# Graph network: three summing layers, edge attention, layer norms

A Trainium2 kernel in raw Bass, and a series of changes to it. Each change is traced through the code, then its result is given.

The kernel splits 12500 nodes into 98 chunks of 128 and walks them in 25 blocks of up to four chunks, while the 200000 edges are handled in 1664 tiles that each pair a row of 128 edges with a window of 128 nodes. For the first three edge sums GpSimd gathers feature rows into 16 slots, TensorE multiplies them by one-hot matrices into PSUM, and VectorE adds each tile's sum into its window of `agg`. Between the sums, block loops run the dense layers, a first normalisation with `bn_stats` and `bn_aggr`, and the projections read from PSUM banks 4 to 7 by ScalarE and VectorE. The attention pass forms exponentials and their sums per node, reweights the edges through `weights_of`, sums again, and a closing loop normalises the result. Orders between engines come from hand-placed semaphores, and so do those within an engine beyond its queue order; `own` counts VectorE instructions that VectorE itself waits for.

## The inputs

The reference program's inputs, by name, type and shape:

~~~text
x: float32 [12500, 128]
src: int32 [200000]
dst: int32 [200000]
L0_gnn_W1: float32 [3, 128, 128]
L0_gnn_b1: float32 [3, 128]
L0_gnn_W2: float32 [3, 128, 128]
L0_gnn_b2: float32 [3, 128]
L0_gnn_eps: float32 [3]
L1_gnn_w: float32 [256, 128]
L1_gnn_a: float32 [128, 1]
~~~

## The kernel

This version passes the check below. Parts that the changes do not touch are left out, as marked.

~~~python
from contextlib import ExitStack
import numpy as np
import concourse.bass as bass
from concourse import mybir
from concourse.alu_op_type import AluOpType as ALU
f32 = mybir.dt.float32
bf16 = mybir.dt.bfloat16
i32 = mybir.dt.int32
i16 = mybir.dt.int16
ACT = mybir.ActivationFunctionType
AX = mybir.AxisListType.X
PE_E, DVE_E, SP_E = mybir.EngineType.PE, mybir.EngineType.DVE, mybir.EngineType.SP
P = 128
D = 128
N = 12500
E = 200000
LAYERS = 3
C = 4
W = C * P
CHUNKS = -(-N // P)
NPAD = CHUNKS * P
BLOCKS = -(-CHUNKS // C)
LAST = BLOCKS - 1
C_LAST = CHUNKS - LAST * C
N_LAST = N - (CHUNKS - 1) * P
WINS = CHUNKS
ROWS = -(-E // P)
TPI = 16
HALF = TPI // 2
FULL = ROWS // TPI
LEFT = ROWS - FULL * TPI
HALVES = 2 * (FULL + 1)
T = -(-(ROWS + WINS - 1) // TPI) * TPI
TURNS = T // TPI
GROUPS = T // HALF
SPARE = T - (ROWS + WINS - 1)
ARRIVALS = ROWS + SPARE
RG = -(-T // P)
QROWS = RG * P
QPAD = QROWS * P
QUAD = 4
QUADS = TPI // QUAD
PAIRS = TPI // 2
BANKS = 4
PW = D + 1
ROW = PW + D
WINDOW = 2048
NEG_SLOPE = 0.2
LN_EPS = 1e-5
EP = 125
EC = E // EP
PP, PC = 112, 116
HI = CHUNKS
LAYER_A, LAYER_B = LAYERS, LAYERS + 1
# ... lines 55 to 57 left out
    def __init__(self, eng, sem):
        self.eng, self.sem, self.base, self.k, self.outer = eng, sem, 0, 0, []
    def add(self, ins):
        ins.then_inc(self.sem, 1)
        self.k += 1
    def wait(self):
        self.eng.wait_ge(self.sem, self.base + self.k)
    def enter(self, turn, per_turn):
        self.outer.append((self.base, self.k, per_turn))
        self.base, self.k = self.base + self.k + turn * per_turn, 0
    def leave(self, turns):
        base, k, per_turn = self.outer.pop()
        assert self.k == per_turn, f"a turn adds {self.k}, not {per_turn}"
        self.base, self.k = base, k + turns * per_turn
def gnn(nc, x, src, dst, w1, b1, w2, b2, eps, w, a, out):
    ctx = ExitStack()
    with ctx:
        def sb(name, shape, dt):
            return ctx.enter_context(nc.sbuf_tensor(name, shape, dt))
        def sem(name):
            return ctx.enter_context(nc.semaphore(name))
        def sems(name, n):
            return [sem(f"{name}{i}") for i in range(n)]
        ds = bass.ds
        edge_src = nc.dram_tensor("edge_src", (QROWS, P), i32).ap()
        edge_dst = nc.dram_tensor("edge_dst", (QROWS, P), i32).ap()
        rel_rows = nc.dram_tensor("rel_rows", (QROWS, P), i16).ap()
        lo_rows = nc.dram_tensor("lo_rows", (QROWS, P), i16).ap()
        tile_info = nc.dram_tensor("tile_info", (2 * RG, P), i32).ap()
        table_g = nc.dram_tensor("table_g", (NPAD, D), f32).ap()
        table_p = nc.dram_tensor("table_p", (NPAD, ROW), f32).ap()
        x1_of = nc.dram_tensor("x1_of", (QROWS, P, D), f32).ap()
# ... lines 90 to 92 left out
        def per_tile(at, dt=f32):
            return big[:, at:at + QROWS].bitcast(dt).rearrange("p (r e) -> p r e", r=RG)
        def per_tile16(at):
            return big[:, at:at + QROWS // 2].bitcast(i16).rearrange("p (r e) -> p r e", r=RG)
# ... lines 97 to 105 left out
        assert 15 * QROWS // 2 <= CHUNKS * PW
        given_src = big[0:EP, 0:EC].bitcast(i32)
        given_dst = big[0:EP, EC:2 * EC + 1].bitcast(i32)
        given_bi = big[0:EP, 2 * EC + 1:3 * EC + 2].bitcast(i32)
        given_b = big[0:EP, 3 * EC + 2:4 * EC + 3]
        given_down = big[0:EP, 4 * EC + 3:5 * EC + 3]
        pad_at = 5 * EC + 3
        pad_src = big[0:PP, pad_at:pad_at + PC].bitcast(i32)
        pad_dst = big[0:PP, pad_at + PC:pad_at + 2 * PC].bitcast(i32)
        iota_i = big[:, pad_at + 2 * PC:pad_at + 2 * PC + P].bitcast(i32)
        assert pad_at + 2 * PC + P <= CHUNKS * PW
        hi_t = big[:, 0:T]
        lo_row = big[:, T:T + HALF * P].bitcast(i16).rearrange("p (s e) -> p s e", s=2)
        lo_hot = big[:, T + HALF * P:T + 2 * HALF * P].bitcast(bf16).rearrange("p (s e) -> p s e", s=2)
        misc = T + 2 * HALF * P
        chosen = big[:, misc:misc + HALF * HI].rearrange("p (j h) -> p j h", j=HALF)
        rden = big[:, misc + HALF * HI:misc + (HALF + 1) * HI]
        rden_at = misc + (HALF + 1) * HI
        rden_3 = big[:, rden_at:rden_at + 3 * HI // 2].bitcast(bf16).rearrange("p (k h) -> p k h", k=3)
        turn_at = rden_at + 3 * HI // 2
        rden_e = big[:, turn_at:turn_at + TPI]
        weight = big[:, turn_at + TPI:turn_at + 2 * TPI]
        rel_now = big[:, turn_at + 2 * TPI:turn_at + 3 * TPI]
        src_r = sb("src_r", [P, QROWS], i32)
        src_t = sb("src_t", [P, T], i32)
        rel_t = sb("rel_t", [P, T], f32)
        exp_t = sb("exp_t", [P, TPI + T], f32)
        rows = sb("rows", [P, TPI * ROW], f32)
        slots = rows[:, :].rearrange("p (t f) -> p t f", t=TPI)
        hot = sb("hot", [P, HALF, P], f32)
        idx_now = sb("idx_now", [P, TPI], i32)
        tile_row = sb("tile_row", [1, QROWS], i32)
        need_row = sb("need_row", [1, QROWS // HALF], i32)
        work = sb("work", [P, 13 * W + 3 * C * ROW], f32)
        z_t = work[:, 0:2 * W].rearrange("p (s w) -> p s w", s=2)
        g_rows = work[:, 2 * W:4 * W].rearrange("p (s c d) -> p s c d", s=2, c=C)
        hid = work[:, 4 * W:6 * W].rearrange("p (s w) -> p s w", s=2)
        y = work[:, 6 * W:8 * W].rearrange("p (s c d) -> p s c d", s=2, c=C)
        x_in = work[:, 8 * W:11 * W].rearrange("p (s c d) -> p s c d", s=3, c=C)
        x1_t = work[:, 11 * W:13 * W].rearrange("p (s w) -> p s w", s=2)
        p_rows = work[:, 13 * W:13 * W + 3 * C * ROW].rearrange("p (s c f) -> p s c f", s=3, c=C)
        norm = work[:, 13 * W:16 * W].rearrange("p (s c d) -> p s c d", s=3, c=C)
        hot_t = work[:, 0:QUADS * W].rearrange("p (q e) -> p q e", q=QUADS)
        rel_row = work[:, 4 * W:4 * W + HALF * P].bitcast(i16).rearrange("p (h e) -> p h e", h=2)
        pos = work[:, 6 * W:6 * W + BANKS * 2 * P].rearrange("p (s k d) -> p s k d", s=BANKS, k=2)
        den_hot = work[:, 8 * W:8 * W + 8 * 2 * P].rearrange("p (s h n) -> p s h n", s=8, h=2)
        stats = sb("stats", [P, 2, C, 6], f32)
        mean_var = sb("mean_var", [P, 3, C, 2], f32)
        std = sb("std", [P, 3, C], f32)
        ln_eps = sb("ln_eps", [P, 1], f32)
        rstd = sb("rstd", [P, 3, C], f32)
        shift = sb("shift", [P, 3, C], f32)
        ident = sb("ident", [P, P], f32)
        zeros = sb("zeros", [P, P], bf16)
        iota_f = sb("iota_f", [P, P], f32)
        node_i = sb("node_i", [P, 1], i32)
        node_c = sb("node_c", [P, 1], f32)
        steps_down = sb("steps_down", [P, 1], f32)
        unordered = sb("unordered", [1, 1], i32)
        edge_place = sb("edge_place", [P, 1], f32)
        edge_place_i = sb("edge_place_i", [P, 1], i32)
        edge_now = sb("edge_now", [P, 2], i32)
        taken = [0]
        def piece(n):
            taken[0] += n
            assert taken[0] <= 13 * W + 3 * C * ROW
            return work[:, taken[0] - n:taken[0]]
# ... lines 173 to 219 left out
        psum = ctx.enter_context(nc.psum_tensor("psum", [P, 8, W], f32))
# ... lines 221 to 315 left out
        CONSTS = 10
        WEIGHTS = 10
        DEN_TILES_PE = [(), (), range(0, 3), range(3, 6), range(6, 9), range(9, 12), range(12, 14), range(14, TPI)]
        DEN_TILES_DVE = [range(0, 4), range(4, 8), range(8, 11), range(11, 14), range(14, TPI), (), (), ()]
        USED = HALF
        def stand_alone(eng):
            eng.sem_inc(passed, 1)
        def load_tiles(first, engine):
            _, values = nc.values_load_multi_w_load_instructions(
                tile_row[0:1, ds(first, HALF)], engines=(engine,), min_val=0, max_val=(WINS - 1) * WINDOW + T - WINS,
                skip_runtime_bounds_check_because="a tile's window and row, by their making")
            return list(values)
        def window_of(tile):
            return (tile >> (WINDOW.bit_length() - 1)).with_bounds(max_val=WINS - 1)
        def row_of(tile):
            return tile & (WINDOW - 1)
        def slot_of(tile):
            return tile & (TPI - 1)
        def n_chunks(b):
            return C_LAST if b == LAST else C
        def agg_chunk(c):
            return agg[:, c * D:(c + 1) * D]
        def agg_block(b):
            return agg[:, b * W:b * W + n_chunks(b) * D]
        def by_chunk(ap, n):
            return ap.rearrange("p (c d) -> p c d", c=n)
        def x_rows(ap, b):
            if b != LAST:
                return [(slice(0, P), slice(0, C), ap[b * W:(b + 1) * W, :].rearrange("(c p) d -> p c d", p=P))]
            n0 = LAST * W
            n1 = n0 + (C_LAST - 1) * P
            return [(slice(0, P), slice(0, C_LAST - 1), ap[n0:n1, :].rearrange("(c p) d -> p c d", p=P)),
                    (slice(0, N_LAST), slice(C_LAST - 1, C_LAST), ap[n1:N, :].rearrange("(c p) d -> p c d", c=1))]
        def table_block(table, b):
            n = n_chunks(b)
            return table[b * W:b * W + n * P, :].rearrange("(c p) f -> p c f", p=P)
        def uses(b, k):
            return b // k
        def x_parts(b):
            return 2 if b == LAST else 1
        def gathers(no, j, turn):
            laps = FULL + 1 if j < LEFT else FULL
            return 16 * (no * laps + turn + 1)
        def flip(eng, bank, rows_in, n):
            for c in range(n):
                ins = eng.transpose(bank[:, c * P:(c + 1) * P], rows_in(c), ident[:, :])
            return ins
        block = ctx.enter_context(nc.Block())
        @block.sync
        def _(sp):
# ... lines 366 to 391 left out
            def stage_half(h, half):
                sp.dma_start(idx_now[:, h * HALF:(h + 1) * HALF], src_r[:, ds(half * HALF, HALF)]).then_inc(staged[h], 16)
            def free_half(no, h, turn):
                half = 2 * turn + h
                need = sp.value_load(need_row[0:1, ds(half, 1)], min_val=HALF, max_val=T)
                if no == LAYER_A:
                    sp.wait_ge(kept[h], 32 * (turn + 1))
                    stand_alone(sp)
                sp.wait_ge(rows_used, USED + no * T + need)
                sp.sem_inc(free, 1)
            def relay_quad(no, q, turn, n):
                for j in range(q * QUAD, q * QUAD + n):
                    sp.wait_ge(row_in[j], gathers(no, j, turn))
                    sp.sem_inc(arrived, 1)
                if no == LAYER_A:
                    sp.dma_start(x1_of[ds(turn * TPI + q * QUAD, n), :, :].rearrange("r e d -> e r d"),
                                 slots[:, q * QUAD:q * QUAD + n, PW:ROW]).then_inc(kept[q // 2], 16)
            def begin(no):
                sp.wait_ge(rows_used, USED + no * T)
                for h in range(2):
                    stage_half(h, h)
                    sp.sem_inc(free, 1)
            def relay(no):
                with sp.Fori(0, FULL) as i:
                    for h in range(2):
                        for q in range(2 * h, 2 * h + 2):
                            relay_quad(no, q, i, QUAD)
                        stage_half(h, 2 * i + h + 2)
                        free_half(no, h, i)
                for q in range(-(-LEFT // QUAD)):
                    relay_quad(no, q, FULL, min(QUAD, LEFT - q * QUAD))
                sp.sem_inc(arrived, SPARE)
            def store_g(stage_no, b):
                s = b % 2
                sp.wait_ge(g_rows_done, stage_no * BLOCKS + b + 1)
                sp.dma_start(table_block(table_g, b), g_rows[:, s, 0:n_chunks(b), :]).then_inc(table_out[s], 16)
            def load_x(b):
                for p, c, rows_of_x in x_rows(x, b):
                    sp.dma_start(x_in[p, b % 3, c, :], rows_of_x).then_inc(x_loaded[b % 3], 16)
# ... lines 431 to 449 left out
            for k in range(BLOCKS + 2):
                if k + 3 < BLOCKS:
                    sp.wait_ge(y_done, k + 1)
                    load_x(k + 3)
                if k >= 2:
                    b = k - 2
                    sp.wait_ge(p_taken, b + 1)
                    sp.dma_start(table_block(table_p, b), p_rows[:, b % 3, 0:n_chunks(b), :]).then_inc(p_stored[b % 3], 16)
            begin(LAYER_A)
            relay(LAYER_A)
            for h in range(2):
                sp.wait_ge(kept[h], 32 * FULL + 16 * (2 if h == 0 else -(-(LEFT - HALF) // QUAD)))
            sp.wait_ge(rows_used, USED + LAYER_B * T)
            def load_quad(q, turn, n):
                sp.dma_start(slots[:, q * QUAD:q * QUAD + n, 0:D],
                             x1_of[ds(turn * TPI + q * QUAD, n), :, :].rearrange("r e d -> e r d")).then_inc(x1_in[q], 16)
            for q in range(QUADS):
                load_quad(q, 0, QUAD)
            def stream_turn(turn, last):
                for h in range(2):
# ... lines 470 to 472 left out
                    need = sp.value_load(need_row[0:1, ds(2 * turn + h, 1)], min_val=HALF, max_val=T)
                    sp.wait_ge(rows_used, USED + LAYER_B * T + need)
                    stand_alone(sp)
                    for q in range(2 * h, 2 * h + 2):
# ... lines 477 to 493 left out
        def _(pool):
# ... lines 495 to 522 left out
            def gather_edges(table, to, landed):
                for r in range(RG):
                    pool.indirect_dma_start(out=to[:, r, :], out_offset=None, in_=table,
                                            in_offset=bass.IndirectOffsetOnAxis(ap=row_i[:, r:r + 1], axis=0)) \
                        .then_inc(landed, 16)
            pool.wait_ge(pairs_ready, 1)
            gather_edges(edge_dst, g_dst, dst_in)
            def gather_half(no, turn, h, table, wide, n):
                pool.wait_ge(staged[h], 16 * (no * (FULL + 1) + turn + 1))
                pool.wait_ge(free, no * HALVES + 2 * turn + h + 1)
                stand_alone(pool)
                for j in range(h * HALF, h * HALF + n):
                    pool.indirect_dma_start(out=slots[:, j, 0:wide], out_offset=None, in_=table,
                                            in_offset=bass.IndirectOffsetOnAxis(ap=idx_now[:, j:j + 1], axis=0)) \
                        .then_inc(row_in[j], 16)
            def gather_rows(no, table, wide):
                with pool.Fori(0, FULL) as i:
                    for h in range(2):
                        gather_half(no, i, h, table, wide, HALF)
                gather_half(no, FULL, 0, table, wide, HALF)
                gather_half(no, FULL, 1, table, wide, LEFT - HALF)
# ... lines 544 to 565 left out
            def weigh_half(turn, h):
                pool.wait_ge(weight_ready, 2 * turn + h + 1)
                pool.wait_ge(rel_kept, 2 * turn + h + 1)
                for j in range(HALF):
                    t = h * HALF + j
                    pool.wait_ge(rows_used, LAYER_B * T + turn * TPI + t + 1)
                    stand_alone(pool)
                    pool.tensor_scalar(hot[:, j, :], iota_f[:, :], rel_now[:, t:t + 1], weight[:, t:t + 1],
                                       ALU.is_equal, ALU.mult).then_inc(hot_w_ready, 1)
# ... lines 575 to 578 left out
        def _(act):
# ... lines 580 to 584 left out
            def row_of(of, l):
                return of[l, :].rearrange("(o d) -> o d", o=1).to_broadcast([P, D])
# ... lines 587 to 595 left out
            X_PARTS, PART = 4, -(-(CHUNKS - 1) // 4)
# ... lines 597 to 606 left out
            for k in range(X_PARTS):
                c0, c1 = k * PART, CHUNKS if k == X_PARTS - 1 else (k + 1) * PART
                act.activation(agg[:, c0 * D:c1 * D], agg[:, c0 * D:c1 * D], ACT.Copy, scale=eps1[:, 0:1]).then_inc(agg_scaled, 1)
            act.wait_ge(w21_done, LAYERS - 1)
            for l in range(LAYERS - 1):
                act.activation(w21[:, l, :], ps[6][:, l * D:(l + 1) * D], ACT.Copy)
                act.activation(b21[:, l, :], ps[7][:, l * D:(l + 1) * D], ACT.Copy).then_inc(w21_taken, 1)
            def take_z(k):
                act.wait_ge(z_flipped, k + 1)
                if k >= 2:
                    act.wait_ge(up_done, k - 1)
                n = n_chunks(k)
                act.activation(z_t[:, k % 2, 0:n * P], ps[k % 2][:, 0:n * P], ACT.Copy).then_inc(z_taken, 1)
            def relu(stage_no, k, bank, ready, bias):
                act.wait_ge(ready, stage_no * BLOCKS + k + 1)
                if k >= 2:
                    act.wait_ge(down_done, stage_no * BLOCKS + k - 1)
                n = n_chunks(k)
                if bias:
                    ins = act.activation(hid[:, k % 2, 0:n * P], bank[:, 0:n * P], ACT.Relu, bias=b1_s[:, :])
                else:
                    ins = act.activation(hid[:, k % 2, 0:n * P], bank[:, 0:n * P], ACT.Relu)
                ins.then_inc(hid_done, 1)
            def deviation(m, s, n):
                act.wait_ge(var_ready, m + 1)
                act.activation(std[:, s, 0:n], mean_var[:, s, 0:n, 1], ACT.Sqrt, bias=ln_eps[:, :]).then_inc(std_ready, 1)
            for k in range(BLOCKS + 1):
                if k < BLOCKS:
# ... lines 635 to 639 left out
            for k in range(BLOCKS + 2):
# ... lines 641 to 651 left out
                if k >= 2:
                    act.wait_ge(pq_done, b + 1)
                    act.activation(p_rows[:, b % 3, 0:n, 0:PW], psum[:, 4:4 + n, 0:PW], ACT.Copy).then_inc(p_taken, 1)
            act.sem_inc(pos_ready, BANKS)
            def load_rel(h, turn):
                act.dma_start(rel_row[:, h, :], rel_rows[ds(turn * TPI + h * HALF, HALF), :]
                              .rearrange("(o g) e -> o (g e)", o=1).to_broadcast([P, HALF * P])).then_inc(rel_in[h], 16)
            def exponentials(i):
                act.wait_ge(masked, i + 1)
                act.activation(exp_now[:, :], masked_s[:, :], ACT.Exp).then_inc(exp_ready, 1)
                act.wait_ge(exp_ready, i + 1)
                act.activation(exp_t[:, ds(i * TPI, TPI)], exp_now[:, :], ACT.Copy).then_inc(exp_kept, 1)
            def score_turn(i, last):
                exponentials(i)
                for j in range(PAIRS):
                    if not last and j % (PAIRS // 2) == 1:
                        h = j // (PAIRS // 2)
                        act.wait_ge(hot_t_ready, i * QUADS + 2 * h + 2)
                        load_rel(h, i + 1)
                    act.wait_ge(rows_used, USED + LAYER_A * T + i * TPI + 2 * j + 2)
                    act.wait_ge(score_ready, i * PAIRS + j + 1)
                    act.activation(pos[:, j % BANKS, :, :], by_chunk(ps[j % BANKS][:, 0:2 * PW], 2)[:, :, 0:D],
                                   ACT.Relu).then_inc(pos_ready, 1)
# ... lines 675 to 681 left out
            act.wait_ge(lo_out, 16)
            act.wait_ge(rows_used, USED + LAYER_B * T)
            def load_lo(s, group):
                act.dma_start(lo_row[:, s, :], lo_rows[ds(group * HALF, HALF), :]
                              .rearrange("(o g) e -> o (g e)", o=1).to_broadcast([P, HALF * P])).then_inc(lo_in[s], 16)
            def prepare(turn, h, more):
                group = 2 * turn + h
                if more:
                    act.wait_ge(lo_hot_ready, 2 * (group + 1))
                    load_lo(h, group + 2)
                act.wait_ge(hot_w_ready, HALF * (group + 1))
                act.activation(rel_now[:, h * HALF:(h + 1) * HALF], rel_t[:, ds(turn * TPI + h * HALF, HALF)],
                               ACT.Copy).then_inc(rel_kept, 1)
# ... lines 695 to 716 left out
        def _(pe):
# ... lines 718 to 742 left out
            for l in range(LAYERS - 1):
                pe.wait_ge(w2_taken, l + 1)
                pe.matmul(ps[6][:, l * D:(l + 1) * D], w2_flat[:, l, :], w1_next[:, l, :], start=True, stop=True)
                pe.matmul(ps[7][:, l * D:(l + 1) * D], b2_wide[:, l, :], w1_next[:, l, :], start=True,
                          stop=True).then_inc(w21_done, 1)
            def flip_edges(no, of):
                for q in range(QUADS):
                    m = no * QUADS + q
                    if m >= BANKS:
                        pe.wait_ge(g_taken, m - BANKS + 1)
                    for r in range(4 * q, min(4 * q + 4, RG)):
                        ins = pe.transpose(ps[m % BANKS][:, (r - 4 * q) * P:(r - 4 * q + 1) * P], of[:, r, :], ident[:, :])
                    ins.then_inc(g_flipped, 1)
# ... lines 756 to 760 left out
            pe.wait_ge(info_in, 32)
            def wait_row(no, tile):
                pe.wait_ge(arrived, row_of(tile) + (no * ARRIVALS + 1))
            def rows_of(tile, wide):
                return rows[:, ds(slot_of(tile) * ROW, wide)]
            def sum_tiles(no, done, hots, hot0, per_hot):
                with pe.Fori(0, GROUPS) as g:
                    tiles = load_tiles(g * HALF, PE_E)
                    for j in range(HALF):
                        pe.wait_ge(bank_free, done + g * HALF + j + 1)
                        if j % per_hot == 0:
                            pe.wait_ge(hots, hot0 + g * (HALF // per_hot) + j // per_hot + 1)
                        wait_row(no, tiles[j])
                        pe.matmul(ps[j][:, 0:D], hot[:, j, :], rows_of(tiles[j], D), start=True, stop=True).then_inc(rows_used, 1)
                pe.wait_ge(bank_free, USED + done + T)
            def flip_z(stage_no, k, bank):
                n = n_chunks(k)
                flip(pe, bank, lambda c: agg_chunk(k * C + c), n).then_inc(z_flipped, 1)
            def down(stage_no, k, bank, weight):
                n = n_chunks(k)
                pe.wait_ge(hid_done, stage_no * BLOCKS + k + 1)
                for c in range(n):
                    ins = pe.matmul(bank[:, c * D:(c + 1) * D], hid[:, k % 2, c * P:(c + 1) * P], weight, start=True, stop=True)
                ins.then_inc(down_done, 1)
            sum_tiles(0, 0, hot_ready, 0, QUAD)
            pe.wait_ge(w21_taken, LAYERS - 1)
            for k in range(BLOCKS + 2):
                if k < BLOCKS:
# ... lines 789 to 820 left out
            for k in range(BLOCKS + 2):
# ... lines 822 to 825 left out
                if k >= 2:
# ... lines 827 to 829 left out
                    if b >= 1:
                        pe.wait_ge(x1_taken, b)
                    flip(pe, ps[2], lambda c: p_rows[:, b % 3, c, PW:ROW], n).then_inc(x1_flipped, 1)
                if k < BLOCKS:
                    if k >= 2:
                        pe.wait_ge(y_done, k - 1)
                    down(2, k, ps[1 + 2 * (k % 2)], w2_s[:, :])
                if k >= 2:
# ... lines 838 to 840 left out
                    if b >= 1:
                        pe.wait_ge(p_taken, b)
                        pe.wait_ge(q_taken, b)
                    for c in range(n):
                        ins = pe.matmul(ps[4 + c][:, 0:2 * PW], x1_t[:, b % 2, c * P:(c + 1) * P], w_pq[:, :], start=True, stop=True)
                    ins.then_inc(pq_done, 1)
            pe.wait_ge(p_taken, BLOCKS)
            pe.wait_ge(q_taken, BLOCKS)
            def add_den(t, n):
                pe.wait_ge(den_hot_ready, n + 1)
                pe.matmul(den_ps, den_hot[:, t % 8, 1, :], den_hot[:, t % 8, 0, 0:HI],
                          start=False, stop=False).then_inc(den_added, 1)
            pe.matmul(den_ps, zeros[:, :], zeros[:, 0:HI], start=True, stop=False)
            with pe.Fori(0, TURNS) as i:
                for h in range(2):
                    tiles = load_tiles(i * TPI + h * HALF, PE_E)
                    for j in range(h * PAIRS // 2, (h + 1) * PAIRS // 2):
# ... lines 858 to 860 left out
                        for k in range(2):
# ... lines 862 to 864 left out
                            pe.matmul(sums, hot_t[:, t // QUAD, (t % QUAD) * P:(t % QUAD + 1) * P],
                                      q_rows[:, ds(window_of(tile) * PW, PW)], start=True, stop=False)
                            wait_row(LAYER_A, tile)
                            pe.matmul(sums, ident[:, :], rows_of(tile, PW),
                                      start=False, stop=True).then_inc(rows_used, 1)
                        for t in DEN_TILES_PE[j]:
                            add_den(t, i * TPI + t)
            for t in range(TPI):
                add_den(t, T + t)
            pe.matmul(den_ps, zeros[:, :], zeros[:, 0:HI], start=False, stop=True).then_inc(den_added, 1)
            def look_up(s, group):
                pe.wait_ge(lo_hot_ready, 2 * (group + 1))
                for j in range(HALF):
                    to = ps[4 + 2 * s + j // QUAD][:, (j % QUAD) * HI:(j % QUAD + 1) * HI]
                    for k in range(3):
                        ins = pe.matmul(to, lo_hot[:, s, j * P:(j + 1) * P], rden_3[:, k, :], start=(k == 0), stop=(k == 2))
                ins.then_inc(looked_up, 1)
            def sum_half(turn, h):
                group = 2 * turn + h
                tiles = load_tiles(group * HALF, PE_E)
                for j in range(HALF):
                    t = group * HALF + j
                    if j % 2 == 0:
                        pe.wait_ge(bank_free, 3 * T + t + 2)
                    pe.wait_ge(hot_w_ready, 2 * HALF + t + 1)
                    wait_row(LAYER_B, tiles[j])
                    pe.matmul(ps[j // 2][:, (j % 2) * D:(j % 2 + 1) * D], hot[:, j, :], rows_of(tiles[j], D),
                              start=True, stop=True).then_inc(rows_used, 1)
            pe.wait_ge(rden_ready, 1)
            look_up(0, 0)
# ... lines 895 to 903 left out
        def _(dve):
            own = Count(dve, dve_own)
            dve.sem_inc(bank_free, HALF)
            dve.sem_inc(score_ready, BANKS)
            dve.memset(agg_chunk(CHUNKS - 1), 0.0).then_inc(zeroed, 1)
            dve.memset(zeros[:, :], 0.0)
            dve.memset(hilo[:, :, :], 0.0)
# ... lines 911 to 1008 left out
            def take_edges(no, to):
                for q in range(QUADS):
                    m = no * QUADS + q
                    wide = min(4 * P, QROWS - 4 * P * q)
                    dve.wait_ge(g_flipped, m + 1)
                    dve.tensor_copy(to[:, 4 * P * q:4 * P * q + wide], ps[m % BANKS][:, 0:wide]).then_inc(g_taken, 1)
            take_edges(0, src_r)
            dve.wait_ge(dst_in, 16 * RG)
            own.add(dve.tensor_tensor(g_rel, g_dst, tile_wv[:, :].rearrange("p (r o) -> p r o", o=1).to_broadcast([P, RG, P]), ALU.subtract))
            own.wait()
            dve.tensor_copy(g_rel16, g_rel).then_inc(g_ready, 1)
            take_edges(1, rel_t)
            dve.wait_ge(info_in, 32)
            dve.wait_ge(g_taken, 2 * QUADS)
            dve.wait_ge(agg_scaled, 4)
            def hot_quad(group, q):
                first = group * HALF + q * QUAD
                dve.tensor_tensor(hot[:, q * QUAD:(q + 1) * QUAD, :],
                                  iota_f[:, :].rearrange("p (o n) -> p o n", o=1).to_broadcast([P, QUAD, P]),
                                  rel_t[:, ds(first, QUAD)].rearrange("p (t o) -> p t o", o=1).to_broadcast([P, QUAD, P]),
                                  ALU.is_equal).then_inc(hot_ready, 1)
            def add_tile(no, t, tile, sums, summed=1):
                if summed:
                    dve.wait_ge(rows_used, USED + no * T + t + summed)
                dve.wait_ge(bank_free, HALF + min(no, LAYERS) * T + t)
                to = agg[:, ds(window_of(tile) * D, D)]
                dve.tensor_tensor(to, to, sums, ALU.add).then_inc(bank_free, 1)
            def layer_sums(l):
                dve.wait_ge(rows_used, USED + l * T)
                for q in range(2):
                    hot_quad(0, q)
                def sum_group(group, last):
                    tiles = load_tiles(group * HALF, DVE_E)
                    for q in range(2):
                        for j in range(q * QUAD, (q + 1) * QUAD):
                            add_tile(l, group * HALF + j, tiles[j], ps[j][:, 0:D])
                        if not last:
                            hot_quad(group + 1, q)
                with dve.Fori(0, GROUPS - 1) as g:
                    sum_group(g, False)
                sum_group(GROUPS - 1, True)
            def table_rows(stage_no):
                for b in range(BLOCKS):
                    s, n = b % 2, n_chunks(b)
                    dve.wait_ge(down_done, stage_no * BLOCKS + b + 1)
                    before_b = len(range(s, b, 2)) + stage_no * len(range(s, BLOCKS, 2))
                    if before_b:
                        dve.wait_ge(table_out[s], 16 * before_b)
                    dve.tensor_tensor(g_rows[:, s, 0:n, :], by_chunk(ps[4 + s][:, 0:n * D], n),
                                      b21[:, stage_no, :].rearrange("p (o d) -> p o d", o=1).to_broadcast([P, n, D]),
                                      ALU.add).then_inc(g_rows_done, 1)
                    dve.wait_ge(g_rows_done, stage_no * BLOCKS + b + 1)
                    dve.scalar_tensor_tensor(by_chunk(agg_block(b), n), g_rows[:, s, 0:n, :], eps1[:, stage_no + 1:stage_no + 2],
                                             b1_wide[:, stage_no, :].rearrange("p (o d) -> p o d", o=1).to_broadcast([P, n, D]),
                                             ALU.mult, ALU.add).then_inc(agg_set, 1)
                dve.wait_ge(agg_set, (stage_no + 1) * BLOCKS)
            dve.wait_ge(w21_taken, LAYERS - 1)
            layer_sums(0)
            table_rows(0)
            dve.wait_ge(src_in, 16 * RG)
            dve.wait_ge(rel_out, 16)
            own.add(dve.tensor_single_scalar(g_lo, g_src, P - 1, ALU.bitwise_and))
            own.add(dve.tensor_copy(g_srcf, g_src))
            own.wait()
            dve.tensor_copy(g_lo16, g_lo).then_inc(g_ready, 1)
            take_edges(2, src_t)
            layer_sums(1)
            table_rows(1)
            layer_sums(2)
            def moments(ready, value, of, k, n):
                dve.wait_ge(ready, value)
                for c in range(n):
                    ins = dve.bn_stats(stats[:, k % 2, c, :], of(c))
                own.add(ins)
                own.wait()
                for c in range(n):
                    ins = dve.bn_aggr(mean_var[:, k % 3, c, :], stats[:, k % 2, c, :])
                ins.then_inc(var_ready, 1)
            def inverse(m, s, n):
                dve.wait_ge(var_ready, m + 1)
                dve.wait_ge(std_ready, m + 1)
                own.add(dve.reciprocal(rstd[:, s, 0:n], std[:, s, 0:n]))
                own.wait()
            dve.wait_ge(lo_out, 16)
            for k in range(BLOCKS + 2):
                if k < BLOCKS:
                    s, n = k % 2, n_chunks(k)
                    dve.wait_ge(down_done, 2 * BLOCKS + k + 1)
                    dve.wait_ge(x_biased, k + 1)
                    dve.tensor_tensor(y[:, s, 0:n, :], by_chunk(ps[1 + 2 * s][:, 0:n * D], n), x_in[:, k % 3, 0:n, :],
                                      ALU.add).then_inc(y_done, 1)
                    moments(y_done, k + 1, lambda c: y[:, s, c, :], k, n)
                    inverse(k, k % 3, n)
                    if k >= 3:
                        dve.wait_ge(p_stored[k % 3], 16 * (k // 3))
                        dve.wait_ge(x1_kept, k - 2)
                    for c in range(n):
                        ins = dve.tensor_scalar(p_rows[:, k % 3, c, PW:ROW], y[:, s, c, :], mean_var[:, k % 3, c, 0:1],
                                                rstd[:, k % 3, c:c + 1], ALU.subtract, ALU.mult)
                    ins.then_inc(x1_done, 1)
                if k >= 2:
                    b = k - 2
                    n = n_chunks(b)
                    dve.wait_ge(pq_done, b + 1)
                    dve.wait_ge(p_taken, b + 1)
                    dve.tensor_copy(q_rows[:, b * C * PW:(b * C + n) * PW].rearrange("p (c f) -> p c f", c=n),
                                    psum[:, 4:4 + n, PW:2 * PW]).then_inc(q_taken, 1)
            def den_tile(t, n):
                dve.wait_ge(den_added, n + 1)
                dve.tensor_scalar(den_hot[:, t % 8, 0, 0:HI], iota_f[:, 0:HI], hilo[:, 0, t:t + 1], exp_now[:, t:t + 1],
                                  ALU.is_equal, ALU.mult)
                dve.tensor_scalar(den_hot[:, t % 8, 1, :], iota_f[:, 0:P], hilo[:, 1, t:t + 1], None,
                                  ALU.is_equal).then_inc(den_hot_ready, 1)
            def scores(i, j):
                dve.wait_ge(pos_ready, BANKS + i * PAIRS + j + 1)
                for k in range(2):
                    ins = dve.tensor_tensor_reduce(out=pos[:, j % BANKS, k, :], in0=pos[:, j % BANKS, k, :], in1=a_08[:, :], scale=1.0,
                                                   scalar=ps[j % BANKS][:, k * PW + D:(k + 1) * PW], op0=ALU.mult, op1=ALU.add,
                                                   accum_out=score[:, 2 * j + k:2 * j + k + 1])
                ins.then_inc(score_ready, 1)
            def mask_scores(i):
                dve.wait_ge(score_ready, BANKS + i * PAIRS)
                own.add(dve.tensor_tensor(score[:, :], score[:, :], inside[:, :], ALU.mult))
                own.wait()
                dve.tensor_tensor(masked_s[:, :], score[:, :], outside[:, :], ALU.add).then_inc(masked, 1)
            def hot_pairs(i, d):
                if d % 2 == 0:
                    dve.wait_ge(rel_in[d // 2], 16 * (i + 1))
                dve.wait_ge(rows_used, USED + LAYER_A * T + (i - 1) * TPI + QUAD * (d + 1))
                dve.tensor_scalar(hot_t[:, d, :], rel_row[:, d // 2, (d % 2) * QUAD * P:(d % 2 + 1) * QUAD * P],
                                  node_c[:, 0:1], None, ALU.is_equal).then_inc(hot_t_ready, 1)
# ... lines 1140 to 1173 left out
            for t in range(TPI):
                den_tile(t, T + t)
            dve.wait_ge(rows_used, USED + LAYER_B * T)
            own.add(dve.tensor_single_scalar(src_t[:, :], src_t[:, :], 7, ALU.logical_shift_right))
            own.wait()
            dve.tensor_copy(hi_t, src_t[:, :]).then_inc(hi_ready, 1)
            dve.wait_ge(den_added, 8 + T + TPI + 1)
            own.add(dve.tensor_scalar(rden, den_ps, float(np.finfo(np.float32).tiny), None, ALU.max))
# ... lines 1182 to 1188 left out
                own.wait()
                own.add(dve.tensor_copy(rden_3[:, k, :], rden))
                own.wait()
            dve.sem_inc(rden_ready, 1)
            dve.wait_ge(hi_ready, 1)
            dve.wait_ge(exp_kept, TURNS + 1)
            def hot_lo(s, group, lap):
                dve.wait_ge(lo_in[s], 16 * (lap + 1))
                for q in range(2):
                    dve.tensor_scalar(lo_hot[:, s, q * QUAD * P:(q + 1) * QUAD * P], lo_row[:, s, q * QUAD * P:(q + 1) * QUAD * P],
                                      node_c[:, 0:1], None, ALU.is_equal).then_inc(lo_hot_ready, 1)
            def weights_of(s, group):
                dve.wait_ge(looked_up, group + 1)
                for j in range(HALF):
                    of = ps[4 + 2 * s + j // QUAD][:, (j % QUAD) * HI:(j % QUAD + 1) * HI]
                    ins = dve.scalar_tensor_tensor(chosen[:, j, :], iota_f[:, 0:HI], hi_t[:, ds(group * HALF + j, 1)], of,
                                                   ALU.is_equal, ALU.mult, accum_out=rden_e[:, s * HALF + j:s * HALF + j + 1])
                own.add(ins)
                own.wait()
                dve.wait_ge(hot_w_ready, HALF * (group + 1))
                dve.tensor_tensor(weight[:, s * HALF:(s + 1) * HALF], rden_e[:, s * HALF:(s + 1) * HALF],
                                  exp_t[:, ds(TPI + group * HALF, HALF)], ALU.mult).then_inc(weight_ready, 1)
            def add_half(turn, h):
                group = 2 * turn + h
                tiles = load_tiles(group * HALF, DVE_E)
                for j in range(HALF):
                    add_tile(LAYER_B, group * HALF + j, tiles[j], ps[j // 2][:, (j % 2) * D:(j % 2 + 1) * D], 2 - 2 * (j % 2))
            hot_lo(0, 0, 0)
            hot_lo(1, 1, 0)
            weights_of(0, 0)
            hot_lo(0, 2, 1)
            with dve.Fori(0, TURNS - 2) as i:
                own.enter(i, 2)
                for h in range(2):
                    weights_of(1 - h, 2 * i + h + 1)
                    hot_lo(1 - h, 2 * i + h + 3, i + 1 + h)
                    add_half(i, h)
                own.leave(TURNS - 2)
            weights_of(1, GROUPS - 3)
            hot_lo(1, GROUPS - 1, TURNS - 1)
            add_half(TURNS - 2, 0)
            weights_of(0, GROUPS - 2)
            add_half(TURNS - 2, 1)
            weights_of(1, GROUPS - 1)
            add_half(TURNS - 1, 0)
            add_half(TURNS - 1, 1)
            dve.wait_ge(bank_free, HALF + 4 * T)
            for k in range(BLOCKS + 1):
                if k < BLOCKS:
                    if k >= 3:
                        dve.wait_ge(out_ready, k - 2)
                    moments(bank_free, HALF + 4 * T, lambda c: agg_chunk(k * C + c), k, n_chunks(k))
                if k >= 1:
                    b = k - 1
                    s, n = b % 3, n_chunks(b)
                    inverse(BLOCKS + b, s, n)
                    dve.scalar_tensor_tensor(shift[:, s, 0:n], mean_var[:, s, 0:n, 0], -1.0, rstd[:, s, 0:n],
                                             ALU.mult, ALU.mult).then_inc(shift_ready, 1)
_INS = ["x", "src", "dst", "L0_gnn_W1", "L0_gnn_b1", "L0_gnn_W2", "L0_gnn_b2", "L0_gnn_eps", "L1_gnn_w", "L1_gnn_a"]
def kernel(**inputs):
    import concourse.bacc as bacc
    from concourse.bass_utils import run_bass_kernel_spmd
    nc = bacc.Bacc("TRN2", target_bir_lowering=False, num_devices=1)
    arrays, args = {}, []
    for name in _INS:
        given = np.ascontiguousarray(inputs[name])
        arrays[f"in_{name}"] = given
        args.append(nc.dram_tensor(f"in_{name}", given.shape, mybir.dt.from_np(given.dtype), kind="ExternalInput").ap())
    out = nc.dram_tensor("out", (N, D), f32, kind="ExternalOutput").ap()
    gnn(nc, *args, out)
    return run_bass_kernel_spmd(nc, [arrays], core_ids=[0]).results[0]["out"]
~~~

## The check

Each version is built for the chip and then run in the instruction-level simulator with its race detector on. The run must end, and the outputs must be finite and agree with the reference within bounds. A version can fail by a data race (a PSUM bank conflict among them), a semaphore race, a deadlock, NaN or inf, wrong values, a read of memory that it has not written, or a refusal by the build. The simulator fills memory that was never written with NaN and refuses most reads of bytes that still belong to an earlier tile.

## Change 1, to the kernel above

~~~diff
--- before.py
+++ after.py
@@ -118,14 +118,12 @@
         lo_row = big[:, T:T + HALF * P].bitcast(i16).rearrange("p (s e) -> p s e", s=2)
         lo_hot = big[:, T + HALF * P:T + 2 * HALF * P].bitcast(bf16).rearrange("p (s e) -> p s e", s=2)
         misc = T + 2 * HALF * P
-        chosen = big[:, misc:misc + HALF * HI].rearrange("p (j h) -> p j h", j=HALF)
-        rden = big[:, misc + HALF * HI:misc + (HALF + 1) * HI]
-        rden_at = misc + (HALF + 1) * HI
-        rden_3 = big[:, rden_at:rden_at + 3 * HI // 2].bitcast(bf16).rearrange("p (k h) -> p k h", k=3)
-        turn_at = rden_at + 3 * HI // 2
-        rden_e = big[:, turn_at:turn_at + TPI]
-        weight = big[:, turn_at + TPI:turn_at + 2 * TPI]
-        rel_now = big[:, turn_at + 2 * TPI:turn_at + 3 * TPI]
+        chosen = big[:, misc:misc + HI]
+        rden = big[:, misc + HI:misc + 2 * HI]
+        rden_3 = big[:, misc + 2 * HI:misc + 2 * HI + 3 * HI // 2].bitcast(bf16).rearrange("p (k h) -> p k h", k=3)
+        rden_e = big[:, misc + 4 * HI:misc + 4 * HI + TPI]
+        weight = big[:, misc + 4 * HI + TPI:misc + 4 * HI + 2 * TPI]
+        rel_now = big[:, misc + 4 * HI + 2 * TPI:misc + 4 * HI + 3 * TPI]
         src_r = sb("src_r", [P, QROWS], i32)
         src_t = sb("src_t", [P, T], i32)
         rel_t = sb("rel_t", [P, T], f32)
@@ -149,7 +147,7 @@
         rel_row = work[:, 4 * W:4 * W + HALF * P].bitcast(i16).rearrange("p (h e) -> p h e", h=2)
         pos = work[:, 6 * W:6 * W + BANKS * 2 * P].rearrange("p (s k d) -> p s k d", s=BANKS, k=2)
         den_hot = work[:, 8 * W:8 * W + 8 * 2 * P].rearrange("p (s h n) -> p s h n", s=8, h=2)
-        stats = sb("stats", [P, 2, C, 6], f32)
+        stats = sb("stats", [P, C, 6], f32)
         mean_var = sb("mean_var", [P, 3, C, 2], f32)
         std = sb("std", [P, 3, C], f32)
         ln_eps = sb("ln_eps", [P, 1], f32)
@@ -1075,14 +1073,14 @@
             layer_sums(1)
             table_rows(1)
             layer_sums(2)
-            def moments(ready, value, of, k, n):
+            def moments(ready, value, of, s, n):
                 dve.wait_ge(ready, value)
                 for c in range(n):
-                    ins = dve.bn_stats(stats[:, k % 2, c, :], of(c))
+                    ins = dve.bn_stats(stats[:, c, :], of(c))
                 own.add(ins)
                 own.wait()
                 for c in range(n):
-                    ins = dve.bn_aggr(mean_var[:, k % 3, c, :], stats[:, k % 2, c, :])
+                    ins = dve.bn_aggr(mean_var[:, s, c, :], stats[:, c, :])
                 ins.then_inc(var_ready, 1)
             def inverse(m, s, n):
                 dve.wait_ge(var_ready, m + 1)
@@ -1097,7 +1095,7 @@
                     dve.wait_ge(x_biased, k + 1)
                     dve.tensor_tensor(y[:, s, 0:n, :], by_chunk(ps[1 + 2 * s][:, 0:n * D], n), x_in[:, k % 3, 0:n, :],
                                       ALU.add).then_inc(y_done, 1)
-                    moments(y_done, k + 1, lambda c: y[:, s, c, :], k, n)
+                    moments(y_done, k + 1, lambda c: y[:, s, c, :], k % 3, n)
                     inverse(k, k % 3, n)
                     if k >= 3:
                         dve.wait_ge(p_stored[k % 3], 16 * (k // 3))
@@ -1110,7 +1108,6 @@
                     b = k - 2
                     n = n_chunks(b)
                     dve.wait_ge(pq_done, b + 1)
-                    dve.wait_ge(p_taken, b + 1)
                     dve.tensor_copy(q_rows[:, b * C * PW:(b * C + n) * PW].rearrange("p (c f) -> p c f", c=n),
                                     psum[:, 4:4 + n, PW:2 * PW]).then_inc(q_taken, 1)
             def den_tile(t, n):
@@ -1201,7 +1198,7 @@
                 dve.wait_ge(looked_up, group + 1)
                 for j in range(HALF):
                     of = ps[4 + 2 * s + j // QUAD][:, (j % QUAD) * HI:(j % QUAD + 1) * HI]
-                    ins = dve.scalar_tensor_tensor(chosen[:, j, :], iota_f[:, 0:HI], hi_t[:, ds(group * HALF + j, 1)], of,
+                    ins = dve.scalar_tensor_tensor(chosen, iota_f[:, 0:HI], hi_t[:, ds(group * HALF + j, 1)], of,
                                                    ALU.is_equal, ALU.mult, accum_out=rden_e[:, s * HALF + j:s * HALF + j + 1])
                 own.add(ins)
                 own.wait()
@@ -1237,7 +1234,7 @@
                 if k < BLOCKS:
                     if k >= 3:
                         dve.wait_ge(out_ready, k - 2)
-                    moments(bank_free, HALF + 4 * T, lambda c: agg_chunk(k * C + c), k, n_chunks(k))
+                    moments(bank_free, HALF + 4 * T, lambda c: agg_chunk(k * C + c), k % 3, n_chunks(k))
                 if k >= 1:
                     b = k - 1
                     s, n = b % 3, n_chunks(b)
~~~

The change shrinks `chosen` to one row and `stats` to one slot, passes `moments` a slot index, and drops the `p_taken` wait before the copy into `q_rows`. Two things are to be checked: whether each `bn_stats` in the closing loop overwrites `stats` only after the preceding block's `bn_aggr` has read it, and whether `pq_done` alone sufficiently orders the PSUM read into `q_rows`.

In the closing loop, block 0 issues four `bn_stats`, an `own.wait()`, then four `bn_aggr` that read `stats`. `inverse` stands under `if k >= 1:`, so VectorE does not wait for those `bn_aggr` at `k` = 0. At `k` = 1 the `bank_free` count of 8 + 4 * 1664 = 6664 is already met, and `bn_stats` rewrites the only slot with no semaphore after the read. That is a fault, but a late one.

The copy into `q_rows` runs earlier, first at `k` = 2 of the `x1` loop. `pq_done` reaching 1 releases ScalarE's read of `psum[:, 4:4 + n, 0:PW]` and equally VectorE's read of `psum[:, 4:4 + n, PW:2 * PW]`. With `n` = 4 both cover banks 4 to 7 on 128 partitions; columns 0–128 and 129–257 share each 512-column bank. TensorE's waits on `p_taken` and `q_taken` guard only its next write.

The Trainium skill's page "PSUM — Partial Sum Buffer" counts two engines' reads of one bank and quadrant as a collision. This conflict is met before the `stats` reuse and before `weights_of`, whose eight unordered writes now share one `chosen` row.

Verdict: it fails with a data race.

Result: the version failed with a data race.

~~~text
PsumBankConflict: PSUM bank conflict (core 0): Activation READ(psum) and the earlier DVE READ(psum) both use PSUM bank 4, partitions 0-31, and nothing orders them: the earlier instruction is DVE instruction #6454 and engine Activation is only synchronized with DVE instructions through #6448. Two engines may not access one 2048-byte PSUM bank within the same 32-partition quadrant at the same time, reads included and whether or not their bytes overlap (here partitions 0-127 on DVE and 0-127 on Activation): the bank is one single-ported RAM per partition and the hardware does not arbitrate. On trn2 the NEFF runs to completion and NRT reports TRAINIUM_NC_ERROR_TYPE_PSUM_COLLISION (NRT_EXEC_COMPLETED_WITH_ERR, code 1004), a colliding read can return corrupted data and a colliding Activation or DVE write is mostly dropped; measured for every pairing of a PE write, an Activation read or write and a DVE read or write in one block, clean across quadrants and across banks. Order the two with a semaphore wait, or put them on different banks. (neuron-cc's scheduler fences such pairs, in a pass concourse does not run; Tile serializes the accesses to each PSUM bank.)
[cut]
~~~

## Change 2, to the kernel above

~~~diff
--- before.py
+++ after.py
@@ -1097,7 +1097,7 @@
                     dve.wait_ge(x_biased, k + 1)
                     dve.tensor_tensor(y[:, s, 0:n, :], by_chunk(ps[1 + 2 * s][:, 0:n * D], n), x_in[:, k % 3, 0:n, :],
                                       ALU.add).then_inc(y_done, 1)
-                    moments(y_done, k + 1, lambda c: y[:, s, c, :], k, n)
+                    moments(y_done, k + 1, lambda c: y[:, s, c, :], k % 3, n)
                     inverse(k, k % 3, n)
                     if k >= 3:
                         dve.wait_ge(p_stored[k % 3], 16 * (k // 3))
@@ -1237,7 +1237,7 @@
                 if k < BLOCKS:
                     if k >= 3:
                         dve.wait_ge(out_ready, k - 2)
-                    moments(bank_free, HALF + 4 * T, lambda c: agg_chunk(k * C + c), k, n_chunks(k))
+                    moments(bank_free, HALF + 4 * T, lambda c: agg_chunk(k * C + c), k % 3, n_chunks(k))
                 if k >= 1:
                     b = k - 1
                     s, n = b % 3, n_chunks(b)
~~~

Both calls of `moments` now pass `k % 3` in place of `k`, so the function derives its `stats` and `mean_var` slots from the reduced index. Two things are to be checked: whether `mean_var` still lands in the slot that `deviation` reads, and whether blocks 2 and 3 of the closing loop, which now share a `stats` slot, use it in order.

`moments` writes `mean_var[:, k % 3, c, :]`, and with the reduced argument the index is (`k` % 3) % 3, which equals `k` % 3 for every block. `inverse(k, k % 3, n)`, the `tensor_scalar` on `mean_var[:, k % 3, c, 0:1]` and the closing `s, n = b % 3, n_chunks(b)` keep their indices, and `deviation` takes its slot as an unchanged argument. Writers and readers still meet in the same slot.

The `stats` slot becomes (`k` % 3) % 2: 0, 1, 0, 0, 1, 0. In the closing loop, block 2's four `bn_aggr` are followed by `inverse` for block 1. Its `var_ready` wait of 27 covers only block 1, but it then issues `reciprocal` behind those `bn_aggr`, and `own.wait()` waits for it. VectorE's queue is strict FIFO and increments fire on completion (the Trainium skill, "PSUM — Partial Sum Buffer"), so block 2's reads are over before block 3's `bn_stats` issues.

Blocks 0 and 1, with no `inverse` between them, use slots 0 and 1. In the `x1` loop `inverse` waits for `var_ready` at `k + 1` before the next block.

Verdict: it passes the check.

Result: the version passed the check.

## Change 3, on top of change 2

~~~diff
--- before.py
+++ after.py
@@ -149,7 +149,7 @@
         rel_row = work[:, 4 * W:4 * W + HALF * P].bitcast(i16).rearrange("p (h e) -> p h e", h=2)
         pos = work[:, 6 * W:6 * W + BANKS * 2 * P].rearrange("p (s k d) -> p s k d", s=BANKS, k=2)
         den_hot = work[:, 8 * W:8 * W + 8 * 2 * P].rearrange("p (s h n) -> p s h n", s=8, h=2)
-        stats = sb("stats", [P, 2, C, 6], f32)
+        stats = sb("stats", [P, C, 6], f32)
         mean_var = sb("mean_var", [P, 3, C, 2], f32)
         std = sb("std", [P, 3, C], f32)
         ln_eps = sb("ln_eps", [P, 1], f32)
@@ -1075,14 +1075,14 @@
             layer_sums(1)
             table_rows(1)
             layer_sums(2)
-            def moments(ready, value, of, k, n):
+            def moments(ready, value, of, s, n):
                 dve.wait_ge(ready, value)
                 for c in range(n):
-                    ins = dve.bn_stats(stats[:, k % 2, c, :], of(c))
+                    ins = dve.bn_stats(stats[:, c, :], of(c))
                 own.add(ins)
                 own.wait()
                 for c in range(n):
-                    ins = dve.bn_aggr(mean_var[:, k % 3, c, :], stats[:, k % 2, c, :])
+                    ins = dve.bn_aggr(mean_var[:, s, c, :], stats[:, c, :])
                 ins.then_inc(var_ready, 1)
             def inverse(m, s, n):
                 dve.wait_ge(var_ready, m + 1)
~~~

The change gives `stats` a single slot instead of two and has `moments` take the `mean_var` slot directly as `s`. Two things are to be checked: whether in the closing loop block 1's `bn_stats` writes `stats` only after block 0's `bn_aggr` has read it, and whether in the `x1` loop `inverse` orders each block's `bn_aggr` before the next block's `bn_stats`.

The closing loop runs `moments` first and `inverse` only under `if k >= 1:`. At `k` = 0 it issues four `bn_stats`, an `own.wait()` for them, and four `bn_aggr` that read `stats[:, c, :]`; the iteration ends there. At `k` = 1 `moments` waits for `bank_free` at `HALF + 4 * T` = 6664, a value block 0 already waited for, and issues `bn_stats` into `stats[:, 0, :]`. With one slot this is the row that block 0's first `bn_aggr` reads. The last `own.wait()` covered block 0's `bn_stats`, not its `bn_aggr`, and no `var_ready` wait lies between: the write is unordered after the read.

In the `x1` loop `inverse(k, k % 3, n)` follows each `moments` and waits for `var_ready` at `k + 1`, the increment of that block's last `bn_aggr`, before the next `bn_stats`. That place holds, as do later closing blocks, where a waited `reciprocal` follows each `bn_aggr`.

VectorE's queue is strict FIFO, so the read starts first, but no semaphore puts its end before the write; that is what the detector requires, and it is missing at closing block 1.

Verdict: it fails with a data race.

Result: the version failed with a data race.

~~~text
RaceCondition: Single-core race (core 0)
WRITE(stats) without proper synchronization with prior op READ(stats) which is DVE instruction #18788, but this WRITE is only synchronized with DVE instructions through #18787.
Prior Instruction I-9172 : DVE BNStatsAggregate wait:S[dve_own]>=10611 out=[dt.float32@mean_var_set:[[24, 128], [1, 2]]] in=[dt.float32@stats_set:[[24, 128], [1, 6]]] 
Current Instruction I-9177 : DVE BNStats wait:S[bank_free]>=6664 out=[dt.float32@stats_set:[[24, 128], [1, 6]]] in=[dt.float32@agg_set+512:[[12544, 128], [1, 128]]] 
~~~

## Change 4, on top of change 2

~~~diff
--- before.py
+++ after.py
@@ -118,14 +118,12 @@
         lo_row = big[:, T:T + HALF * P].bitcast(i16).rearrange("p (s e) -> p s e", s=2)
         lo_hot = big[:, T + HALF * P:T + 2 * HALF * P].bitcast(bf16).rearrange("p (s e) -> p s e", s=2)
         misc = T + 2 * HALF * P
-        chosen = big[:, misc:misc + HALF * HI].rearrange("p (j h) -> p j h", j=HALF)
-        rden = big[:, misc + HALF * HI:misc + (HALF + 1) * HI]
-        rden_at = misc + (HALF + 1) * HI
-        rden_3 = big[:, rden_at:rden_at + 3 * HI // 2].bitcast(bf16).rearrange("p (k h) -> p k h", k=3)
-        turn_at = rden_at + 3 * HI // 2
-        rden_e = big[:, turn_at:turn_at + TPI]
-        weight = big[:, turn_at + TPI:turn_at + 2 * TPI]
-        rel_now = big[:, turn_at + 2 * TPI:turn_at + 3 * TPI]
+        chosen = big[:, misc:misc + HI]
+        rden = big[:, misc + HI:misc + 2 * HI]
+        rden_3 = big[:, misc + 2 * HI:misc + 2 * HI + 3 * HI // 2].bitcast(bf16).rearrange("p (k h) -> p k h", k=3)
+        rden_e = big[:, misc + 4 * HI:misc + 4 * HI + TPI]
+        weight = big[:, misc + 4 * HI + TPI:misc + 4 * HI + 2 * TPI]
+        rel_now = big[:, misc + 4 * HI + 2 * TPI:misc + 4 * HI + 3 * TPI]
         src_r = sb("src_r", [P, QROWS], i32)
         src_t = sb("src_t", [P, T], i32)
         rel_t = sb("rel_t", [P, T], f32)
@@ -149,7 +147,7 @@
         rel_row = work[:, 4 * W:4 * W + HALF * P].bitcast(i16).rearrange("p (h e) -> p h e", h=2)
         pos = work[:, 6 * W:6 * W + BANKS * 2 * P].rearrange("p (s k d) -> p s k d", s=BANKS, k=2)
         den_hot = work[:, 8 * W:8 * W + 8 * 2 * P].rearrange("p (s h n) -> p s h n", s=8, h=2)
-        stats = sb("stats", [P, 2, C, 6], f32)
+        stats = sb("stats", [P, C, 6], f32)
         mean_var = sb("mean_var", [P, 3, C, 2], f32)
         std = sb("std", [P, 3, C], f32)
         ln_eps = sb("ln_eps", [P, 1], f32)
@@ -1075,14 +1073,14 @@
             layer_sums(1)
             table_rows(1)
             layer_sums(2)
-            def moments(ready, value, of, k, n):
+            def moments(ready, value, of, s, n):
                 dve.wait_ge(ready, value)
                 for c in range(n):
-                    ins = dve.bn_stats(stats[:, k % 2, c, :], of(c))
+                    ins = dve.bn_stats(stats[:, c, :], of(c))
                 own.add(ins)
                 own.wait()
                 for c in range(n):
-                    ins = dve.bn_aggr(mean_var[:, k % 3, c, :], stats[:, k % 2, c, :])
+                    ins = dve.bn_aggr(mean_var[:, s, c, :], stats[:, c, :])
                 ins.then_inc(var_ready, 1)
             def inverse(m, s, n):
                 dve.wait_ge(var_ready, m + 1)
@@ -1201,7 +1199,7 @@
                 dve.wait_ge(looked_up, group + 1)
                 for j in range(HALF):
                     of = ps[4 + 2 * s + j // QUAD][:, (j % QUAD) * HI:(j % QUAD + 1) * HI]
-                    ins = dve.scalar_tensor_tensor(chosen[:, j, :], iota_f[:, 0:HI], hi_t[:, ds(group * HALF + j, 1)], of,
+                    ins = dve.scalar_tensor_tensor(chosen, iota_f[:, 0:HI], hi_t[:, ds(group * HALF + j, 1)], of,
                                                    ALU.is_equal, ALU.mult, accum_out=rden_e[:, s * HALF + j:s * HALF + j + 1])
                 own.add(ins)
                 own.wait()
~~~

The change reduces `chosen` to one row shared by all tiles of a half, moves the buffers behind it, and gives `stats` one slot. Two things are to be checked: whether the successive `scalar_tensor_tensor` writes to `chosen` in `weights_of` are ordered as they need to be, and whether `bn_aggr` has read `stats` before the next block's `bn_stats` overwrites it in the closing loop.

`weights_of` waits for `looked_up` once and then issues `HALF` = 8 `scalar_tensor_tensor` in a row. Each has two outputs: `chosen`, and a column of its own in `rden_e` through `accum_out`. With `chosen` cut to `big[:, misc:misc + HI]`, all eight write the same 98 columns. Only the last is given to `own.add(ins)`, and `own.wait()` comes after the loop. So in `weights_of(0, 0)` the write at `j` = 1 follows the write at `j` = 0 with no semaphore between them, an unordered write over a write. The moved buffers do not overlap: `rden_3` ends at `misc` + 343 and `rden_e` starts at `misc` + 392.

In the closing loop, block 0's `bn_aggr` are followed by no `inverse`, because of `if k >= 1:`, and block 1's `bn_stats` waits only for the `bank_free` count of 6664 already reached. With one `stats` slot this is a second fault, but the closing loop stands after every `weights_of`.

The `chosen` fault is met first. No printed line reads `chosen`; the detector rejects the pair of writes all the same.

Verdict: it fails with a data race.

Result: the version failed with a data race.

~~~text
RaceCondition: Single-core race (core 0)
WRITE(big) without proper synchronization with prior op WRITE(big) which is DVE instruction #14836, but this WRITE is only synchronized with DVE instructions through #14833.
Prior Instruction I-8283 : DVE TensorScalarPtr wait:S[looked_up]>=1 out=[dt.float32@big_set+3712:[[12642, 128], [1, 98]], dt.float32@big_set+4104:[[12642, 128], [1, 1]]] in=[dt.float32@iota_f_set:[[128, 128], [1, 98]], dt.float32@big_set:[[12642, 128], [1, 1]], dt.float32@psum_set+2048:[[4096, 128], [1, 98]]] op0=AluOpType.is_equal reverse0=False op1=AluOpType.mult reverse1=False apply_transpose=False is_tensor_scalar_addr=False is_scalar_tensor_tensor=True is_tensor_tensor_scan=False negate_second_output=False 
[cut]
~~~

## Change 5, on top of change 2

~~~diff
--- before.py
+++ after.py
@@ -1237,7 +1237,7 @@
                 if k < BLOCKS:
                     if k >= 3:
                         dve.wait_ge(out_ready, k - 2)
-                    moments(bank_free, HALF + 4 * T, lambda c: agg_chunk(k * C + c), k % 3, n_chunks(k))
+                    moments(bank_free, HALF + 4 * T, lambda c: agg_chunk(k * C + c), k, n_chunks(k))
                 if k >= 1:
                     b = k - 1
                     s, n = b % 3, n_chunks(b)
~~~

The closing loop's call of `moments` passes `k` again instead of `k % 3`, while the earlier loop keeps `k % 3`. Two things are to be checked: whether the closing loop's `mean_var` slot matches the `b % 3` slot that `inverse` and `shift` use, and whether the closing loop's first block reuses its `stats` slot only after the earlier loop's last `bn_aggr` has read it.

At iteration `k` the closing loop calls `moments` with `k`, which writes `mean_var[:, k % 3, c, :]`. Block `b` = `k` - 1 was written one iteration before with index `b`, in slot `b % 3`. `s, n = b % 3, n_chunks(b)` is what `inverse` and `shift` receive, so the slots agree, and block `k` writes a different one. The count agrees too: the earlier loop adds 25 to `var_ready`, and `inverse(BLOCKS + b, s, n)` waits for 25 + `b` + 1.

The earlier loop's last block is `k` = 24; it passes 24 % 3 = 0 and uses `stats` slot 0, as does closing block 0. After its two `bn_aggr`, `inverse(24, 0, 2)` waits for `var_ready` at 25, the increment of the second one; the first stands ahead of it in VectorE's FIFO queue. The closing loop begins after that wait.

Within the closing loop the slots alternate as `k % 2`. Block `k` reuses the slot of block `k` - 2, whose `var_ready` increment `inverse` waited for in iteration `k` - 1. Earlier blocks 2 and 3 share slot 0 across `inverse(2, 2, n)`, which waits for 3.

Verdict: it passes the check.

Result: the version passed the check.

## Change 6, on top of change 2

~~~diff
--- before.py
+++ after.py
@@ -1097,7 +1097,7 @@
                     dve.wait_ge(x_biased, k + 1)
                     dve.tensor_tensor(y[:, s, 0:n, :], by_chunk(ps[1 + 2 * s][:, 0:n * D], n), x_in[:, k % 3, 0:n, :],
                                       ALU.add).then_inc(y_done, 1)
-                    moments(y_done, k + 1, lambda c: y[:, s, c, :], k % 3, n)
+                    moments(y_done, k + 1, lambda c: y[:, s, c, :], k, n)
                     inverse(k, k % 3, n)
                     if k >= 3:
                         dve.wait_ge(p_stored[k % 3], 16 * (k // 3))
~~~

The call of `moments` in the loop that computes `y` passes `k` again instead of `k % 3`, while the closing loop keeps `k % 3`. Two things are to be checked: whether `moments` fills the `mean_var` slot that `inverse(k, k % 3, n)` and the following `tensor_scalar` rely on, and whether consecutive closing-loop blocks sharing a `stats` slot are ordered between `bn_aggr` and `bn_stats`.

In the loop that computes `y`, `moments` now receives `k` and writes `mean_var[:, k % 3, c, :]`. `inverse(k, k % 3, n)` waits for `var_ready` and `std_ready` at `k + 1` and fills `rstd` in slot `k % 3`; the `tensor_scalar` reads `mean_var[:, k % 3, c, 0:1]` and `rstd[:, k % 3, c:c + 1]`. All indices agree. `stats` alternates as `k % 2`, and the `var_ready` wait puts each block's `bn_aggr` before the next block's `bn_stats`.

The closing loop passes `k % 3`, so its `stats` slots run 0, 1, 0, 0, 1, 0, and pairs such as blocks 2 and 3 or 5 and 6 share slot 0. After the first block of such a pair has issued its `bn_aggr`, the same iteration's `inverse` issues a `reciprocal` behind them, and `own.wait()` holds VectorE until it completes. In the strict FIFO queue the `bn_aggr` stand ahead of it, so their reads are over before the next `bn_stats`.

Closing blocks 0 and 1 have no `inverse` between them and use slots 0 and 1. Block 24 of the `y` loop, also in slot 0, is closed by its wait for `var_ready` at 25.

Verdict: it passes the check.

Result: the version passed the check.
